# Layer-1 routed expert blocks: hidden width 176 split as 128 + 48 instead of 88 + 88, across weight layout, gate/up matmuls, activation, product and down projection

A Trainium2 kernel in raw Bass, reviewed for correctness before it was run.

## The reference

~~~python
import numpy as np
import jax
import jax.numpy as jnp
def _softmax(x, axis=-1):
    return jax.nn.softmax(x, axis=axis)
def _gelu(x):
    return jax.nn.gelu(x, approximate=True)
def _silu(x):
    return jax.nn.silu(x)
def _sigmoid(x):
    return jax.nn.sigmoid(x)
def _layernorm(x, axis=-1, eps=1e-05):
    m = jnp.mean(x, axis=axis, keepdims=True)
    v = jnp.var(x, axis=axis, keepdims=True)
    return (x - m) / jnp.sqrt(v + eps)
def _scatter_add(tgt, idx, src, axis=0):
    return tgt.at[idx].add(src)
def _segment_sum(src, seg, n):
    return jax.ops.segment_sum(src, seg, n)
kernel_name = 'mk_seq_postln_d2_jaxref_r8_69c835'
def setup_inputs(seed: int=0):
    np.random.seed(seed)
    _w = jnp.asarray
    def _L0_attn_setup():
        import jax, jax.numpy as jnp
        import numpy as np
        import math
        D_MODEL = 256
        N_HEADS = 16
        D_HEAD = 128
        BATCH = 2
        SEQ = 256
        key = jax.random.key(seed)
        ks = jax.random.split(key, 5)
        std = 0.02
        x = jax.random.normal(ks[0], (BATCH, SEQ, D_MODEL), dtype=jnp.float32)
        W_Q = std * jax.random.normal(ks[1], (N_HEADS, D_HEAD, D_MODEL), dtype=jnp.float32)
        W_K = std * jax.random.normal(ks[2], (N_HEADS, D_HEAD, D_MODEL), dtype=jnp.float32)
        W_V = std * jax.random.normal(ks[3], (N_HEADS, D_HEAD, D_MODEL), dtype=jnp.float32)
        W_O = std * jax.random.normal(ks[4], (N_HEADS, D_MODEL, D_HEAD), dtype=jnp.float32)
        return {'x': x, 'W_Q': W_Q, 'W_K': W_K, 'W_V': W_V, 'W_O': W_O}
    _L0_attn_in = _L0_attn_setup()
    def _L0_ffn_setup():
        import jax, jax.numpy as jnp
        import numpy as np
        HID = 256
        N_EXP = 32
        F_EXP = 96
        TOP_K = 6
        F_SH = 192
        B, S = (1, 128)
        key = jax.random.key(seed)
        ks = jax.random.split(key, 8)
        s = 0.02
        return {'hidden_states': jax.random.normal(ks[0], (B, S, HID), dtype=jnp.float32), 'gate_w': jax.random.normal(ks[1], (HID, N_EXP), dtype=jnp.float32) * s, 'wg': jax.random.normal(ks[2], (N_EXP, HID, F_EXP), dtype=jnp.float32) * s, 'wu': jax.random.normal(ks[3], (N_EXP, HID, F_EXP), dtype=jnp.float32) * s, 'wd': jax.random.normal(ks[4], (N_EXP, F_EXP, HID), dtype=jnp.float32) * s, 'sg': jax.random.normal(ks[5], (HID, F_SH), dtype=jnp.float32) * s, 'su': jax.random.normal(ks[6], (HID, F_SH), dtype=jnp.float32) * s, 'sd': jax.random.normal(ks[7], (F_SH, HID), dtype=jnp.float32) * s}
    _L0_ffn_in = _L0_ffn_setup()
    def _L1_attn_setup():
        import jax, jax.numpy as jnp
        import numpy as np
        B_, S, H = (2, 256, 256)
        E = 2 * H
        P = 64
        NH = E // P
        N = 64
        G = 1
        K = 4
        CS = 32
        CONV_DIM = E + 2 * G * N
        PROJ = E + CONV_DIM + NH
        EPS = 1e-06
        def segment_sum(a):
            l = a.shape[-1]
            a_exp = jnp.broadcast_to(a[..., None], (*a.shape, l))
            a_exp = jnp.where(jnp.tril(jnp.ones((l, l), bool), -1), a_exp, 0.0)
            s = jnp.cumsum(a_exp, axis=-2)
            return jnp.where(jnp.tril(jnp.ones((l, l), bool), 0), s, -jnp.inf)
        key = jax.random.key(seed)
        ks = jax.random.split(key, 8)
        s = 0.02
        return {'x': jax.random.normal(ks[0], (B_, S, H), jnp.float32), 'in_proj_w': jax.random.normal(ks[1], (PROJ, H), jnp.float32) * s, 'conv_w': jax.random.normal(ks[2], (CONV_DIM, K), jnp.float32) * s, 'conv_b': jnp.zeros((CONV_DIM,), jnp.float32), 'dt_bias': jax.random.uniform(ks[3], (NH,), jnp.float32, 0.0, 1.0), 'A_log': jnp.log(jax.random.uniform(ks[4], (NH,), jnp.float32, 1.0, 16.0)), 'D': jnp.ones((NH,), jnp.float32), 'norm_w': jnp.ones((E,), jnp.float32), 'out_proj_w': jax.random.normal(ks[5], (H, E), jnp.float32) * s}
    _L1_attn_in = _L1_attn_setup()
    def _L1_ffn_setup():
        import jax, jax.numpy as jnp
        import numpy as np
        H = 256
        I = 176
        E = 16
        G = 4
        TOPK_GROUP = 2
        K = 4
        SI = 2 * I
        SCALE = 1.0
        NORM = True
        B, S = (4, 64)
        def _swiglu(h):
            g, u = jnp.split(h, 2, axis=-1)
            return jax.nn.silu(g) * u
        def _combine_weights(xt, gate_w):
            T = xt.shape[0]
            scores = jax.nn.softmax(xt @ gate_w.T, axis=-1)
            group_scores = scores.reshape(T, G, E // G).max(axis=-1)
            _, gidx = jax.lax.top_k(group_scores, TOPK_GROUP)
            gmask = jnp.zeros((T, G), bool).at[jnp.arange(T)[:, None], gidx].set(True)
            emask = jnp.repeat(gmask, E // G, axis=1)
            masked = jnp.where(emask, scores, 0.0)
            w, eidx = jax.lax.top_k(masked, K)
            if NORM:
                w = w / (w.sum(-1, keepdims=True) + 1e-20)
            w = w * SCALE
            return jnp.zeros((T, E), xt.dtype).at[jnp.arange(T)[:, None], eidx].add(w)
        key = jax.random.key(seed)
        ks = jax.random.split(key, 6)
        sc = lambda fan_in: 1.0 / np.sqrt(fan_in)
        return {'x': jax.random.normal(ks[0], (B, S, H), jnp.float32), 'gate_w': jax.random.normal(ks[1], (E, H), jnp.float32) * sc(H), 'expert_up_w': jax.random.normal(ks[2], (E, 2 * I, H), jnp.float32) * sc(H), 'expert_down_w': jax.random.normal(ks[3], (E, H, I), jnp.float32) * sc(I), 'shared_up_w': jax.random.normal(ks[4], (2 * SI, H), jnp.float32) * sc(H), 'shared_down_w': jax.random.normal(ks[5], (H, SI), jnp.float32) * sc(SI)}
    _L1_ffn_in = _L1_ffn_setup()
    _d = {'L0_attn_x': _L0_attn_in['x'], 'L0_attn_W_Q': _L0_attn_in['W_Q'], 'L0_attn_W_K': _L0_attn_in['W_K'], 'L0_attn_W_V': _L0_attn_in['W_V'], 'L0_attn_W_O': _L0_attn_in['W_O'], 'L0_ffn_gate_w': _L0_ffn_in['gate_w'], 'L0_ffn_wg': _L0_ffn_in['wg'], 'L0_ffn_wu': _L0_ffn_in['wu'], 'L0_ffn_wd': _L0_ffn_in['wd'], 'L0_ffn_sg': _L0_ffn_in['sg'], 'L0_ffn_su': _L0_ffn_in['su'], 'L0_ffn_sd': _L0_ffn_in['sd'], 'L1_attn_in_proj_w': _L1_attn_in['in_proj_w'], 'L1_attn_conv_w': _L1_attn_in['conv_w'], 'L1_attn_conv_b': _L1_attn_in['conv_b'], 'L1_attn_dt_bias': _L1_attn_in['dt_bias'], 'L1_attn_A_log': _L1_attn_in['A_log'], 'L1_attn_D': _L1_attn_in['D'], 'L1_attn_norm_w': _L1_attn_in['norm_w'], 'L1_attn_out_proj_w': _L1_attn_in['out_proj_w'], 'L1_ffn_gate_w': _L1_ffn_in['gate_w'], 'L1_ffn_expert_up_w': _L1_ffn_in['expert_up_w'], 'L1_ffn_expert_down_w': _L1_ffn_in['expert_down_w'], 'L1_ffn_shared_up_w': _L1_ffn_in['shared_up_w'], 'L1_ffn_shared_down_w': _L1_ffn_in['shared_down_w']}
    _x0 = _d['L0_attn_x']
    _d['L0_attn_x'] = jax.random.normal(jax.random.fold_in(jax.random.key(seed), 1), (8, 256, 256), dtype=_x0.dtype)
    del _x0
    return _d
def reference(L0_attn_x, L0_attn_W_Q, L0_attn_W_K, L0_attn_W_V, L0_attn_W_O, L0_ffn_gate_w, L0_ffn_wg, L0_ffn_wu, L0_ffn_wd, L0_ffn_sg, L0_ffn_su, L0_ffn_sd, L1_attn_in_proj_w, L1_attn_conv_w, L1_attn_conv_b, L1_attn_dt_bias, L1_attn_A_log, L1_attn_D, L1_attn_norm_w, L1_attn_out_proj_w, L1_ffn_gate_w, L1_ffn_expert_up_w, L1_ffn_expert_down_w, L1_ffn_shared_up_w, L1_ffn_shared_down_w):
    def _L0_attn_ref(x, W_Q, W_K, W_V, W_O):
        import jax, jax.numpy as jnp
        import numpy as np
        import math
        D_MODEL = 256
        N_HEADS = 16
        D_HEAD = 128
        BATCH = 2
        SEQ = 256
        d_head = W_Q.shape[1]
        seq_len = x.shape[1]
        scale = 1.0 / math.sqrt(d_head)
        q = jnp.einsum('bsd,hed->bhse', x, W_Q)
        k = jnp.einsum('bsd,hed->bhse', x, W_K)
        v = jnp.einsum('bsd,hed->bhse', x, W_V)
        scores = jnp.einsum('bhse,bhme->bhsm', q, k) * scale
        causal = jnp.triu(jnp.ones((seq_len, seq_len), dtype=bool), k=1)
        scores = jnp.where(causal, jnp.float32(-1000000000.0), scores)
        pattern = jax.nn.softmax(scores, axis=-1)
        z = jnp.einsum('bhsm,bhme->bhse', pattern, v)
        out = jnp.einsum('bhse,hde->bsd', z, W_O)
        return out
    def _L0_ffn_ref(hidden_states, gate_w, wg, wu, wd, sg, su, sd):
        import jax, jax.numpy as jnp
        import numpy as np
        HID = 256
        N_EXP = 32
        F_EXP = 96
        TOP_K = 6
        F_SH = 192
        B, S = (1, 128)
        orig_shape = hidden_states.shape
        x = hidden_states.reshape(-1, HID)
        scores = jax.nn.sigmoid(x @ gate_w)
        topk_w, topk_i = jax.lax.top_k(scores, TOP_K)
        topk_w = topk_w / (jnp.sum(topk_w, axis=-1, keepdims=True) + 1e-20)
        combine = jnp.sum(jax.nn.one_hot(topk_i, N_EXP, dtype=topk_w.dtype) * topk_w[..., None], axis=1)
        g = jnp.einsum('td,edf->tef', x, wg)
        u = jnp.einsum('td,edf->tef', x, wu)
        act = jax.nn.silu(g) * u
        routed = jnp.einsum('tef,efd,te->td', act, wd, combine)
        routed = routed.reshape(orig_shape)
        shared = jax.nn.silu(hidden_states @ sg) * (hidden_states @ su) @ sd
        return routed + shared
    def _L1_attn_ref(x, in_proj_w, conv_w, conv_b, dt_bias, A_log, D, norm_w, out_proj_w):
        import jax, jax.numpy as jnp
        import numpy as np
        B_, S, H = (2, 256, 256)
        E = 2 * H
        P = 64
        NH = E // P
        N = 64
        G = 1
        K = 4
        CS = 32
        CONV_DIM = E + 2 * G * N
        PROJ = E + CONV_DIM + NH
        EPS = 1e-06
        def segment_sum(a):
            l = a.shape[-1]
            a_exp = jnp.broadcast_to(a[..., None], (*a.shape, l))
            a_exp = jnp.where(jnp.tril(jnp.ones((l, l), bool), -1), a_exp, 0.0)
            s = jnp.cumsum(a_exp, axis=-2)
            return jnp.where(jnp.tril(jnp.ones((l, l), bool), 0), s, -jnp.inf)
        b, s, _ = x.shape
        proj = x @ in_proj_w.T
        gate, hBC, dt = jnp.split(proj, [E, E + CONV_DIM], axis=-1)
        xp = jnp.pad(hBC, ((0, 0), (K - 1, 0), (0, 0)))
        conv = sum((xp[:, k:k + s, :] * conv_w[:, k] for k in range(K))) + conv_b
        hBC = jax.nn.silu(conv)
        h, Bm, Cm = jnp.split(hBC, [E, E + G * N], axis=-1)
        dt = jax.nn.softplus(dt + dt_bias)
        A = -jnp.exp(A_log)
        h = h.reshape(b, s, NH, P)
        Bm = jnp.tile(Bm.reshape(b, s, G, N), (1, 1, NH // G, 1))
        Cm = jnp.tile(Cm.reshape(b, s, G, N), (1, 1, NH // G, 1))
        pad = -s % CS
        D_res = D[:, None] * jnp.pad(h, ((0, 0), (0, pad), (0, 0), (0, 0)))
        h = h * dt[..., None]
        A_d = A * dt
        def chunk(t):
            t = jnp.pad(t, ((0, 0), (0, pad)) + ((0, 0),) * (t.ndim - 2))
            return t.reshape(b, -1, CS, *t.shape[2:])
        hc, Ac, Bc, Cc = (chunk(h), chunk(A_d), chunk(Bm), chunk(Cm))
        Ac = jnp.transpose(Ac, (0, 3, 1, 2))
        A_cs = jnp.cumsum(Ac, axis=-1)
        L = jnp.exp(segment_sum(Ac))
        Gm = jnp.einsum('bclhn,bcshn->bclsh', Cc, Bc)
        M = Gm * jnp.transpose(L, (0, 2, 3, 4, 1))
        Y_diag = jnp.einsum('bclsh,bcshp->bclhp', M, hc)
        decay = jnp.exp(A_cs[..., -1:] - A_cs)
        Bdec = Bc * jnp.transpose(decay, (0, 2, 3, 1))[..., None]
        states = jnp.einsum('bclhn,bclhp->bchpn', Bdec, hc)
        states = jnp.concatenate([jnp.zeros_like(states[:, :1]), states], axis=1)
        A_last = jnp.pad(A_cs[..., -1], ((0, 0), (0, 0), (1, 0)))
        dchunk = jnp.transpose(jnp.exp(segment_sum(A_last)), (0, 3, 2, 1))
        new_states = jnp.einsum('bzjh,bzhpn->bjhpn', dchunk, states)
        states = new_states[:, :-1]
        sdo = jnp.exp(A_cs)
        Y_off = jnp.einsum('bclhn,bchpn->bclhp', Cc, states) * jnp.transpose(sdo, (0, 2, 3, 1))[..., None]
        y = (Y_diag + Y_off).reshape(b, -1, NH, P) + D_res
        y = y[:, :s].reshape(b, s, E)
        yf = y * jax.nn.silu(gate)
        var = jnp.mean(yf * yf, axis=-1, keepdims=True)
        yn = norm_w * (yf * jax.lax.rsqrt(var + EPS))
        return yn @ out_proj_w.T
    def _L1_ffn_ref(x, gate_w, expert_up_w, expert_down_w, shared_up_w, shared_down_w):
        import jax, jax.numpy as jnp
        import numpy as np
        H = 256
        I = 176
        E = 16
        G = 4
        TOPK_GROUP = 2
        K = 4
        SI = 2 * I
        SCALE = 1.0
        NORM = True
        B, S = (4, 64)
        def _swiglu(h):
            g, u = jnp.split(h, 2, axis=-1)
            return jax.nn.silu(g) * u
        def _combine_weights(xt, gate_w):
            T = xt.shape[0]
            scores = jax.nn.softmax(xt @ gate_w.T, axis=-1)
            group_scores = scores.reshape(T, G, E // G).max(axis=-1)
            _, gidx = jax.lax.top_k(group_scores, TOPK_GROUP)
            gmask = jnp.zeros((T, G), bool).at[jnp.arange(T)[:, None], gidx].set(True)
            emask = jnp.repeat(gmask, E // G, axis=1)
            masked = jnp.where(emask, scores, 0.0)
            w, eidx = jax.lax.top_k(masked, K)
            if NORM:
                w = w / (w.sum(-1, keepdims=True) + 1e-20)
            w = w * SCALE
            return jnp.zeros((T, E), xt.dtype).at[jnp.arange(T)[:, None], eidx].add(w)
        Bq, Sq, _ = x.shape
        xt = x.reshape(-1, H)
        cw = _combine_weights(xt, gate_w)
        out = jnp.zeros_like(xt)
        for e in range(E):
            a = _swiglu(xt @ expert_up_w[e].T)
            out = out + cw[:, e:e + 1] * (a @ expert_down_w[e].T)
        out = out + _swiglu(xt @ shared_up_w.T) @ shared_down_w.T
        return out.reshape(Bq, Sq, H)
    x = L0_attn_x
    x = _layernorm(x + _L0_attn_ref(x, L0_attn_W_Q, L0_attn_W_K, L0_attn_W_V, L0_attn_W_O), axis=-1)
    x = _layernorm(x + _L0_ffn_ref(x, L0_ffn_gate_w, L0_ffn_wg, L0_ffn_wu, L0_ffn_wd, L0_ffn_sg, L0_ffn_su, L0_ffn_sd), axis=-1)
    x = _layernorm(x + _L1_attn_ref(x, L1_attn_in_proj_w, L1_attn_conv_w, L1_attn_conv_b, L1_attn_dt_bias, L1_attn_A_log, L1_attn_D, L1_attn_norm_w, L1_attn_out_proj_w), axis=-1)
    x = _layernorm(x + _L1_ffn_ref(x, L1_ffn_gate_w, L1_ffn_expert_up_w, L1_ffn_expert_down_w, L1_ffn_shared_up_w, L1_ffn_shared_down_w), axis=-1)
    return x
_drawn_inputs = setup_inputs
def setup_inputs(seed=0):
    import zlib
    import numpy as np
    out = dict(_drawn_inputs(seed))
    spreads = {'L1_attn_conv_b': (0.0, 0.1), 'L1_attn_D': (1.0, 0.2), 'L1_attn_norm_w': (1.0, 0.2)}
    factors = {'L0_attn_W_Q': 4.271,
     'L0_attn_W_K': 4.769,
     'L0_ffn_gate_w': 4.82,
     'L0_ffn_wg': 3.934,
     'L0_ffn_wu': 4.467,
     'L0_ffn_wd': 4.152,
     'L1_attn_dt_bias': 5.722,
     'L1_attn_A_log': 8.0}
    for name, (base, spread) in spreads.items():
        noise = np.random.default_rng([zlib.crc32(name.encode()), seed]).standard_normal(out[name].shape)
        drawn = base * np.exp(spread * noise) if base else spread * noise
        out[name] = jnp.asarray(drawn.astype(out[name].dtype))
    for name, factor in factors.items():
        out[name] = (out[name] * factor).astype(out[name].dtype)
    return out
~~~

## The kernel before

This version passed the check below.

Parts that the change does not touch are left out, as marked.

~~~python
from collections import namedtuple
from contextlib import ExitStack
import concourse.bass as bass
from concourse import mybir
F32 = mybir.dt.float32
F32R = mybir.dt.float32r
I32 = mybir.dt.int32
ALU = mybir.AluOpType
ACT = mybir.ActivationFunctionType
AX = mybir.AxisListType
P = 128
BATCH, SEQ, D = 8, 256, 256
T = BATCH * SEQ
TILES = T // P
DC = D // P
BANK = 512
LN_EPS = 1e-5
QUAD = 4
QUADS = TILES // QUAD
HEADS, DH = 16, 128
HG = 2
GROUPS = HEADS // HG
PAIRS = BATCH // 2
UNITS = PAIRS * HG * 2
JOBS = 2 * HG + 2
WQ, WK, WV, WO = 0, HG * DC * DH, 2 * HG * DC * DH, 3 * HG * DC * DH
WA = 3 * HG * DC * DH + HG * D
MASKED = -1e9 * DH ** 0.5
SCALE = DH ** -0.5
SEL = 40
OUT = -1e30
SENTINEL = -2e30
TAKEN = -3e30
L0 = dict(layer=0, experts=32, width=96, shared=192, top=6, rows=32, reuse=3)
L1 = dict(layer=1, experts=16, width=176, shared=352, top=4, groups=4, top_groups=2, rows=16, reuse=11)
LAYERS = L0, L1
# ... lines 37 to 40 left out
E, NH, HP, NS, TAPS = 512, 8, 64, 64, 4
EJ = E // P
CJ = EJ + 1
PT = 2 * SEQ
SSM_EPS = 1e-6
ROW = 3 * P
TOP_BYTES = 32512
IN_JOBS = 10
PART = 256
IN_ITEM = L0["tiles"]
L1_ITEM = IN_ITEM + -(-IN_JOBS // 3)
SPLITS = 8
ITEMS = SPLITS * (GROUPS - 1)
assert L1_ITEM + L1["tiles"] <= ITEMS
LAG = 2
HALF = P // 2
ROUTED_QUADS = range(3)
def tiles_of(f, q):
    return f["lead"] if f is L1 and q in ROUTED_QUADS else f["tiles"]
STEP_LIST = [(f, q, j) for f in LAYERS for q in range(QUADS) for j in range(tiles_of(f, q))]
STEPS = len(STEP_LIST)
# ... lines 62 to 70 left out
def packed(s):
    f, _, j = step(s)
    return f["shared"] % P == HALF and j == f["shared"] // P
def ups(s):
    return sum(not packed(i) for i in range(s + 1))
def rows_of(s):
    return slice(HALF, P) if packed(s) else slice(0, P)
def combed(s):
    return sum(not shared(i) for i in range(s + 1))
def comb_blocks():
    for f in LAYERS:
        for q in range(QUADS):
            for m in range(f["combs"] if tiles_of(f, q) > f["lead"] else 0):
                s0 = first_step(f, q) + f["lead"] + m * f["reuse"]
                yield f, q, m, s0, s0 + f["reuse"] - 1
COMBS = list(comb_blocks())
def comb_block(s):
    f, q, j = step(s)
    return (QUADS * L0["combs"] if f is L1 else 0) + (q - (len(ROUTED_QUADS) if f is L1 else 0)) * f["combs"] + (j - f["lead"]) // f["reuse"]
def comb_landed(k):
    return sum(16 * (P // COMBS[i][0]["rows"]) for i in range(k % 2, k + 1, 2))
NORM0 = None, 1, 10, 19
ROUTED_TILES = QUAD * len(ROUTED_QUADS)
SLOT = L1["experts"]
TOP = L1["top"]
WIDTH = L1["width"]
PIECE = WIDTH // 2
BLOCK = 128
BLOCK_BITS = 7
REGION = ROUTED_TILES * P
BLOCKS = (REGION * TOP + SLOT * (BLOCK - 1)) // BLOCK
SPARE = BLOCKS - REGION * TOP // BLOCK
LAST_ROW = SLOT * REGION + (SPARE - 1) * BLOCK
UP = 2 * WIDTH
BW = DC * UP + D
ZERO_ROWS = 1280
ZEROED = 3
XS_ROWS = ZERO_ROWS * ZEROED * (GROUPS - 1)
assert LAST_ROW + BLOCK <= XS_ROWS and BLOCKS <= P
XB_RING, BW_RING, OUT_RING = 4, 4, 4
assert XB_RING == PAIRS
assert REGION == 3 * 512 and all(v * 171 >> 9 == v // 3 for v in range((LAST_ROW >> 9) + 1))
def region_of(row):
    return ((row >> 9) * 171) >> 9
Tick = namedtuple("Tick", "gate high down block")
BREAK = first_step(L1, len(ROUTED_QUADS))
HOLD, PAUSES = 1, 4
HELD = first_step(L1, ROUTED_QUADS[-1])
def dense_ticks(a, b):
    at = lambda s: s if a <= s < b else None
    return [Tick(at(s), at(s - 1), at(s - LAG), None) for s in range(a, b + LAG)]
IDLE = Tick(None, None, None, None)
TICKS = dense_ticks(0, HELD) + [IDLE] * HOLD + dense_ticks(HELD, BREAK) + [IDLE] * PAUSES + [Tick(None, None, None, n) for n in range(BLOCKS)] \
# ... lines 124 to 126 left out
QUAD_ROWS = QUAD * TOP
PAIRS_OF = QUAD_ROWS // 2
SCATTERED = {0: [78 + v for v in range(QUAD_ROWS)], 1: [100 + 3 * v // 4 for v in range(QUAD_ROWS)], 2: [113 + v // 3 for v in range(QUAD_ROWS)]}
UNITS_IN = 4
UNITS_OUT = PAIRS_OF * len(ROUTED_QUADS)
COMBINED = [K0 + 2 + 3 * u // 4 for u in range(UNITS_OUT)]
NORM3 = [COMBINED[PAIRS_OF * (q + 1) - 1] + 1 for q in ROUTED_QUADS]
STORED = [n + 3 for n in NORM3]
WEIGHED = {0: B0 + 12, 1: B0 + 18, 2: B0 + 24}
PAIR_SLOTS = 34
NORM, END = -6, 58
FRONT = tuple(PAIR_SLOTS * p for p in range(PAIRS - 1))
MARKS = (NORM, 28), (0, 33), (9, 41), (28, 54), (34, 58), (43, 66), (62, 80), (68, 84), (77, 91), (96, 103), (104, 107), (109, 109), (115, 111), (120, 113), \
    (FRONT[-1] + END, 115)
LAST_MARKS = (NORM, 106), (-2, 108), (0, 113), (8, 118), (16, B0), (END, B0 + 48)
def ticks_of_slots(marks):
    at = {}
    for (v, n), (w, m) in zip(marks, marks[1:]):
        for g in range(v, w):
            at[g] = n + (g - v) * (m - n) // (w - v)
    return at
SLOTS_AT = {}
for _g, _i in sorted(ticks_of_slots(MARKS).items()):
    for _p, _front in enumerate(FRONT):
        SLOTS_AT.setdefault(_i, []).append((_p, _g - _front))
for _o, _i in sorted(ticks_of_slots(LAST_MARKS).items()):
# ... lines 153 to 155 left out
def program(nc, x_rows, x_cols, attn_w, l0_gate, l1_gate, w_all, l1_w, ssm_cols, out_w, out):
    with ExitStack() as ctx:
        def sem(name):
            return ctx.enter_context(nc.semaphore(name))
        def dram(name, shape):
            return nc.dram_tensor(name, shape, F32, kind="Internal").ap()
# ... lines 162 to 169 left out
        class Region:
            def __init__(self, at):
                self.at = at
            def __call__(self, name, shape, dt=F32):
                size = 4
                for n in shape[1:]:
                    size *= n
                t = nc.alloc_sbuf_tensor_at(name, shape, dt, offset=self.at)
                self.at += -(-size // 64) * 64
                assert self.at <= nc.sbuf_usable_end, (name, self.at)
                return t
# ... lines 181 to 191 left out
        psum = ctx.enter_context(nc.psum_tensor("psum", [P, 8, BANK], F32))
        x_loaded = sem("x_loaded")
        const_ready = sem("const_ready")
        ZEROS, TABLES, SENTINELS = 5, 11, 14
# ... lines 196 to 221 left out
        S_BANK, PT_BANK, Z_BANK, O_BANK, QKV_BANK = 0, 2, 3, 4, 6
# ... lines 223 to 255 left out
        GU_RING, D_RING = 3, 3
# ... lines 257 to 276 left out
        IN_RING, DECAY_RING, MIXES = 3, 2, 4
# ... lines 278 to 308 left out
        bw_last = tables("bw_last", [P, BW_RING, D])
        assert tables.at <= top_at, (tables.at, top_at)
        w_split = dram("w_split", [ITEMS, P, 3 * 2 * PART])
        xs = dram("xs", [XS_ROWS, D])
        os = dram("os", [BLOCKS * BLOCK, D])
        comb_dram = [dram(f"l{i}_comb_dram", [f["experts"], T]) for i, f in enumerate(LAYERS)]
        decay_dram = dram("decay_dram", [PAIRS, NH, 2 * ROW])
        raw_loaded, split_stored = ([sem(f"{n}{i}") for i in range(2)] for n in ("raw_loaded", "split_stored"))
# ... lines 317 to 325 left out
        COUNTS, TURNED_ROWS = len(ROUTED_QUADS) + 1, len(ROUTED_QUADS) + 2
        SUMS = len(ROUTED_QUADS) + 1
        scattered = [sem(f"scattered{q}") for q in ROUTED_QUADS]
        bw_loaded = [sem(f"bw_loaded{i}") for i in range(BW_RING)]
        b_stored = [sem(f"b_stored{i}") for i in range(2)]
        xb_turned, xbT_ready, gu_ready, b_gated_ready, bt_ready = (sem(n) for n in ("xb_turned", "xbT_ready", "gu_ready", "b_gated_ready", "bt_ready"))
        b_down_done, b_copied = sem("b_down_done"), sem("b_copied")
        og_loaded = [sem(f"og_loaded{i}") for i in range(UNITS_IN)]
# ... lines 334 to 355 left out
        G_BANK, U_BANK, Y_BANK = 0, 1, 2
        TURN_BANK, GU_BANK, DOWN_BANK = 0, 1, 3
        A_BANK, B_BANK, C_BANK, D_BANK = 4, 5, 6, 7
        RANK_AT, COUNT_AT, ROWS_AT = P, 2 * P, 2 * P + SLOT
        LAST_UNIT = GROUPS * UNITS
        LAST_OUT = GROUPS * 2 * PAIRS
        tap = lambda j, k: cols[:, j * (TAPS + 1) + k:j * (TAPS + 1) + k + 1]
        at = CJ * (TAPS + 1)
        skip_col = lambda j: cols[:, at + j:at + j + 1]
        norm_col = lambda j: cols[:, at + EJ + j:at + EJ + j + 1]
        dt_bias, a_log = cols[0:NH, at + 2 * EJ:at + 2 * EJ + 1], cols[0:NH, at + 2 * EJ + 1:at + 2 * EJ + 2]
        JOB_DT, JOB_BC, JOB_H, JOB_G = 0, 1, 2, 6
        CONV_OF = {JOB_BC: EJ, **{JOB_H + j: j for j in range(EJ)}}
        def chain(out_ap, pairs, start=True, stop=True, **kw):
            for n, (w, m) in enumerate(pairs):
                last = nc.tensor.matmul(out_ap, w, m, start=start and n == 0, stop=stop and n == len(pairs) - 1, **kw)
            return last
        def per_row(t):
            return t.rearrange("p (i a) -> p i a", a=1)
        def norm_banks(n, q):
            if n == 0:
                return C_BANK, D_BANK
            if n == 1:
                return A_BANK, B_BANK
            return D_BANK, D_BANK
        def gu_bank(n):
            return GU_BANK + n % 2
        def up_w(n, c, i):
            at = c * UP + i * PIECE
            return bw[:, n % BW_RING, at:at + PIECE]
        def down_w(n, i):
            return bw_last[0:PIECE, n % BW_RING, :] if i else bw[0:PIECE, n % BW_RING, DC * UP:BW]
        def unit_rows(u):
            return u // (TOP // 2), (2 * (u % (TOP // 2)), 2 * (u % (TOP // 2)) + 1)
        def gate_banks(layer):
            return (D_BANK, D_BANK, D_BANK) if layer else (C_BANK, D_BANK, C_BANK)
        def proj_bank(k):
            if k >= JOB_G:
                return (A_BANK, B_BANK)[(k - JOB_G) % 2]
            return (A_BANK, B_BANK)[k % 2]
        def hT_bank(t):
            return (A_BANK, B_BANK)[t % 2]
        def in_job(k):
            return IN_ITEM + k // 3, k % 3
        def blocks_stored(eng):
            pairs = -(-BLOCKS // 2)
            for i in range(2):
# ... lines 403 to 405 left out
        def _(sp):
# ... lines 407 to 413 left out
            def zero(n):
                by_part = xs.rearrange("(n p r) d -> n p (r d)", p=P, r=ZERO_ROWS // P)
                dst = by_part[n] if isinstance(n, int) else by_part[bass.ds(n, 1)].rearrange("a p w -> p (a w)")
                sp.dma_start(dst.rearrange("p (a w) -> p a w", w=BANK), zeros[:].to_broadcast([P, ZERO_ROWS // P * D // BANK, BANK])) \
                    .then_inc(xs_zeroed, 16)
            def splits(g):
# ... lines 420 to 437 left out
            sp.dma_start(x[:], x_rows.rearrange("(i p) d -> p i d", p=P)).then_inc(x_loaded, 16)
            for i, g in enumerate((l0_gate, l1_gate)):
                sp.dma_start(gate_w[i]["raw"][:], g.rearrange("p c e -> p (c e)")).then_inc(gate_loaded, 16)
            for k in range(2):
# ... lines 442 to 507 left out
                    if n == 0:
                        sp.wait_ge(rows_known, 1)
                    while len(rows_of) > 1:
                        del rows_of[next(iter(rows_of))]
                    _, rows_of[key] = nc.values_load_multi_w_load_instructions(
                        rows_at[0:1, key * 8:key * 8 + 8], engines=[mybir.EngineType.SP], min_val=0, max_val=LAST_ROW,
                        skip_runtime_bounds_check_because="a sum over all experts of rows that exist, whoever chose what")
                return rows_of[key][n % 8]
            def weights_load(n):
                row = first_row_of(n)
                if n == 0:
                    sp.wait_ge(down_done, BREAK)
                wait(sp, b_down_done, n - BW_RING + 1)
                w = l1_w[bass.ds(region_of(row), 1)].rearrange("a p w -> p (a w)")
                sp.dma_start(bw[:, n % BW_RING, 0:BW], w[:, 0:BW]).then_inc(bw_loaded[n % BW_RING], 16)
                sp.dma_start(bw_last[0:PIECE, n % BW_RING, :], w[0:PIECE, BW:BW + D]).then_inc(bw_loaded[n % BW_RING], 16)
            def rows_load(n):
                row = first_row_of(n)
                if n == 0:
                    for q in ROUTED_QUADS:
                        sp.wait_ge(scattered[q], 16 * QUAD_ROWS)
                wait(sp, xb_turned, n - XB_RING + 1)
                sp.dma_start(xb[:, n % XB_RING, :], xs[bass.ds(row, BLOCK)]).then_inc(tokens_loaded[n % XB_RING], 16)
            def block_store(n):
                i, pair = n % 2, n // 2
                if i == 0 and n < BLOCKS - 1:
                    return
                a = n - i
                sp.wait_ge(b_copied, n + 1)
                sp.dma_start(os[a * BLOCK:(n + 1) * BLOCK].rearrange("(i p) d -> p i d", p=P),
                             b_out[:, 2 * (pair % 2):2 * (pair % 2) + i + 1, :]).then_inc(b_stored[pair % 2], 16)
            gu_load(0)
            gu_load(1)
            for i, t in enumerate(TICKS):
                s = t.gate
                if t.block is not None:
                    n = t.block
                    if n + XB_RING < BLOCKS:
                        rows_load(n + XB_RING)
                    if n + BW_RING - 1 < BLOCKS:
                        weights_load(n + BW_RING - 1)
                    if n >= 1:
                        block_store(n - 1)
# ... lines 551 to 562 left out
                for p, o in slots_at(i):
# ... lines 564 to 573 left out
                    if o == 54 and p not in ROUTED_QUADS:
                        comb_store(L1, p)
                for k, (f, _, m, s0, _) in enumerate(COMBS):
                    if s == s0 - 2:
                        comb_load(k)
                if i == B0 - PAUSES:
                    for n in range(BW_RING - 1):
                        weights_load(n)
                if i == B0 - 1:
# ... lines 583 to 590 left out
        def _(pool):
# ... lines 592 to 596 left out
            pool.affine_select(out=causal[:, P:2 * P], in_=causal[:, P:2 * P], compare_op=ALU.is_ge, fill=MASKED,
                               base=0, pattern=[[-1, P]], channel_multiplier=1).then_inc(const_ready, 1)
            pool.memset(zeros[:], 0.0).then_inc(const_ready, 1)
            def low_part(g, part):
                pool.wait_ge(aw_hi_done, 4 * g + part + 1)
# ... lines 602 to 627 left out
            pool.iota(block_no[:], pattern=[[0, 1]], base=0, channel_multiplier=1, allow_small_or_imprecise_dtypes=True).then_inc(const_ready, 1)
            pool.iota(block_row[:], pattern=[[0, 1]], base=0, channel_multiplier=BLOCK, allow_small_or_imprecise_dtypes=True).then_inc(const_ready, 1)
            group(0)
            with pool.Fori(1, GROUPS - 1) as g:
# ... lines 632 to 701 left out
        def _(act):
# ... lines 703 to 794 left out
            def gate(s):
                act.wait_ge(g_ready, s + 1)
                wait(act, t_ready, s - 1)
                to = rows_of(s)
                act.activation(gated[to, s % 2, :], psum[0:to.stop - to.start, G_BANK, :], ACT.Silu).then_inc(gated_ready, 1)
            def high(s):
                if shared(s):
# ... lines 802 to 829 left out
            def conv_silu(p, k):
                i = CONV_OF[k]
                act.wait_ge(taps_done, CJ * p + k - JOB_BC + 1)
                act.activation(conv[:, i, :], conv[:, i, :], ACT.Silu).then_inc(conv_ready, 1)
            def gram_copy(p, b):
                act.wait_ge(gram_ready, 2 * p + b + 1)
                wait(act, mix_ready, NH * p)
                act.activation(gram[:, b], psum[:, C_BANK, 0:ROW], ACT.Copy).then_inc(gram_copied, 1)
            def gate_silu(p, w):
                act.wait_ge(proj_ready, IN_JOBS * p + JOB_G + w + 1)
                wait(act, y_ready, EJ * p + w)
                act.activation(silu_gate[:], psum[:, proj_bank(JOB_G + w), :], ACT.Silu).then_inc(silu_gate_ready, 1)
            def square_and_high(p, j):
                act.wait_ge(y_ready, EJ * p + j + 1)
                if j == 0:
                    wait(act, sum_ready, p)
                    act.activation(square_sum[:], y[:], ACT.Square).then_inc(square_ready, 1)
                else:
                    wait(act, square_added, (EJ - 1) * p + j - 1)
                    act.activation(square[:], y[:], ACT.Square).then_inc(square_ready, 1)
                wait(act, out_ready, 2 * p)
                act.activation(y_hi[:, j, :], y[:], ACT.Copy).then_inc(y_hi_ready, 1)
            def block_turned(n):
                act.wait_ge(xb_turned, n + 1)
                if n >= 2:
                    act.wait_ge(gu_ready, n - 1)
                act.activation(xbT[:, n % 2].rearrange("p c t -> p (c t)"), psum[:, TURN_BANK, 0:DC * BLOCK], ACT.Copy).then_inc(xbT_ready, 1)
            def block_gate(n):
                h = slice(0, PIECE)
                act.wait_ge(gu_ready, n + 1)
                wait(act, bt_ready, n - 1)
                act.activation(b_gated[h, n % 2, :], psum[h, gu_bank(n), 0:2 * BLOCK], ACT.Silu).then_inc(b_gated_ready, 1)
            def block_copy(n):
                act.wait_ge(b_down_done, n + 1)
                pair, i = n // 2, n % 2
                if i == 0:
                    wait(act, b_stored[pair % 2], 16 * (pair // 2))
                act.activation(b_out[:, 2 * (pair % 2) + i, :], psum[:, DOWN_BANK, 0:D], ACT.Copy).then_inc(b_copied, 1)
            for i, t in enumerate(TICKS):
                if t.block == 0:
                    act.wait_ge(down_done, BREAK)
                    block_turned(0)
                    block_turned(1)
                    block_gate(0)
                if t.block is not None:
                    n = t.block
                    if n + 2 < BLOCKS:
# ... lines 877 to 931 left out
        def _(dve):
# ... lines 933 to 1115 left out
            def rows_placed(q):
                tiles = slice(QUAD * q, QUAD * (q + 1))
                of = place[:, tiles, :]
                dve.wait_ge(rank_ready, COUNTS if q == ROUTED_QUADS[-1] else q + 1)
                dve.tensor_tensor(of, psum[:, D_BANK, RANK_AT:RANK_AT + QUAD * SLOT].rearrange("p (i e) -> p i e", e=SLOT),
                                  region_start[:].rearrange("p (a e) -> p a e", a=1).to_broadcast([P, QUAD, SLOT]), ALU.add).then_inc(rank_read, 1)
                dve.wait_ge(rank_read, q + 1)
                chained(dve.tensor_tensor(of, of, mask[:, tiles, :], ALU.mult))
# ... lines 1124 to 1127 left out
            def table():
                bank = psum[:, D_BANK, :]
                chained(dve.tensor_scalar(count_i[:], bank[:, COUNT_AT:COUNT_AT + SLOT], float(BLOCK - 1), None, ALU.add))
                chained(dve.tensor_scalar(blocks_i[:], count_i[:], BLOCK_BITS, None, ALU.logical_shift_right))
                chained(dve.tensor_copy(blocks_f[:], blocks_i[:]))
                chained(dve.tensor_tensor_scan(blocks_sum[:], ones[:, 0:SLOT], blocks_f[:], 0.0, ALU.mult, ALU.add))
                chained(dve.tensor_tensor(jump[:], blocks_sum[:], blocks_f[:], ALU.subtract))
                chained(dve.scalar_tensor_tensor(shift[:], jump[:], float(BLOCK), region_start[:], ALU.mult, ALU.subtract))
                chained(dve.tensor_scalar(jump[:], blocks_f[:], -float(BLOCK), float(REGION), ALU.mult, ALU.add))
                chained(dve.scalar_tensor_tensor(jump[:], blocks_sum[:], block_no[:, 0:1], jump[:], ALU.is_le, ALU.mult))
                chained(dve.tensor_reduce(first_row[:], jump[:], AX.X, ALU.add))
# ... lines 1139 to 1142 left out
            def rows_back(q):
                tiles = slice(QUAD * q, QUAD * (q + 1))
                of = place[:, tiles, :]
                chained(dve.scalar_tensor_tensor(of, of, 1.0, shift[:].rearrange("p (a e) -> p a e", a=1).to_broadcast([P, QUAD, SLOT]), ALU.add, ALU.add))
                chained(dve.tensor_tensor(of, of, mask[:, tiles, :], ALU.mult))
                for u in range(QUAD * q, QUAD * (q + 1)):
# ... lines 1149 to 1151 left out
            def weights_of(q):
                tiles = slice(QUAD * q, QUAD * (q + 1))
                for i in range(QUAD):
                    u = QUAD * q + i
                    last = dve.tensor_tensor(hits[:, i], place[:, u, :].rearrange("p (a e) -> p a e", a=1).to_broadcast([P, TOP, SLOT]),
                                             per_row(places[:, u, 0:TOP]).to_broadcast([P, TOP, SLOT]), ALU.is_equal)
                chained(last)
                for i in range(QUAD):
                    u = QUAD * q + i
                    last = dve.tensor_tensor(hits[:, i], hits[:, i], share[:, u, :].rearrange("p (a e) -> p a e", a=1).to_broadcast([P, TOP, SLOT]), ALU.mult)
                chained(last)
                dve.tensor_reduce(mix_of[:, tiles, 0:TOP], hits[:], AX.X, ALU.add).then_inc(weighed, 1)
                dve.wait_ge(weighed, q + 1)
            def combine_rows(u):
                tile, ks = unit_rows(u)
                to = x[:, tile, :]
                dve.wait_ge(og_loaded[u % UNITS_IN], 32 * (u // UNITS_IN + 1))
                for j, k in enumerate(ks):
                    ins = dve.scalar_tensor_tensor(to, og[:, u % UNITS_IN, j * D:(j + 1) * D], mix_of[:, tile, k:k + 1], to, ALU.mult, ALU.add)
                    if j == 0:
                        chained(ins)
                ins.then_inc(combined, 1)
                dve.wait_ge(combined, u + 1)
            def block_act(n):
                h = slice(0, PIECE)
                dve.wait_ge(b_gated_ready, n + 1)
                wait(dve, b_down_done, n - 1)
                dve.tensor_tensor(b_act[h, n % 2, :], psum[h, gu_bank(n), 2 * BLOCK:4 * BLOCK], b_gated[h, n % 2, :], ALU.mult).then_inc(bt_ready, 1)
            def combine(s):
                if s == BREAK + L1["lead"]:
                    dve.wait_ge(comb_done, combed(BREAK))
                dve.wait_ge(t_ready, s + 1)
                dve.wait_ge(comb_loaded[comb_block(s) % 2], comb_landed(comb_block(s)))
                dve.tensor_tensor(act_sb[:, s % 2, :], act_sb[:, s % 2, :], comb[:, comb_block(s) % 2, :], ALU.mult).then_inc(comb_done, 1)
            def activate(s):
                if not packed(s):
                    dve.wait_ge(u_ready, ups(s))
                dve.wait_ge(gated_ready, s + 1)
                wait(dve, act_lo_ready, s - 1)
                r = rows_of(s)
                dve.tensor_tensor(act_sb[r, s % 2, :], psum[r, G_BANK if packed(s) else U_BANK, :], gated[r, s % 2, :], ALU.mult).then_inc(t_ready, 1)
            def low_half(s):
                dve.wait_ge(act_hi_ready, s + 1)
# ... lines 1195 to 1394 left out
        def _(pe):
            def qkv_job(g, bp, j):
# ... lines 1397 to 1405 left out
                if j < 2 * HG:
                    w0 = (WK if j % 2 else WQ) + j // 2 * DC * DH
                    pairs = []
                    for c in range(DC):
                        w = slice(w0 + c * DH, w0 + (c + 1) * DH)
                        m = slice(bp * BANK, (bp + 1) * BANK)
                        pairs += passes(aw_hi[:, w], aw_lo[:, w], xT_hi[:, c, m], xT_lo[:, c, m])
                    chain(bank, pairs).then_inc(qkv_ready, 1)
                else:
                    for i in range(2):
# ... lines 1416 to 1466 left out
            def gate_logits(f, q):
# ... lines 1468 to 1471 left out
                for c in range(DC):
                    t, w = slice(q * BANK, (q + 1) * BANK), slice(c * e, (c + 1) * e)
                    pairs += passes(hi[:, w], lo[:, w], xT_hi[:, c, t], xT_lo[:, c, t])
                chain(psum[0:e, gate_banks(f["layer"])[0], :], pairs).then_inc(logitT_ready, 1)
            def gate_logits_turn(f, q):
                gi, e = QUADS * f["layer"] + q, f["experts"]
# ... lines 1478 to 1481 left out
            def rank(q):
# ... lines 1483 to 1485 left out
                u = slice(QUAD * q, QUAD * (q + 1))
                chain(to, ((ones[:], prefix[:, u, :]), (before[:], mask[:, u, :]))).then_inc(rank_ready, 1)
            def count():
                pe.matmul(psum[:, D_BANK, COUNT_AT:COUNT_AT + SLOT], ones[:], prefix[:, ROUTED_TILES, :], start=True, stop=True) \
# ... lines 1490 to 1529 left out
            group(GROUPS - 1, False, True)
            def gate_up(s):
                f, q, j = step(s)
                pe.wait_ge(gu_loaded[s % GU_RING], 16 * (s // GU_RING) + 16)
# ... lines 1534 to 1540 left out
                for i, bank, ready in ((0, G_BANK, g_ready), (1, U_BANK, u_ready))[:1 if packed(s) else 2]:
# ... lines 1542 to 1544 left out
                    for c in range(DC):
                        w, t = slice(c * P, (c + 1) * P), slice(q * BANK, (q + 1) * BANK)
                        pairs += passes(gu_w[:, s % GU_RING, i, 0, w], gu_w[:, s % GU_RING, i, 1, w], xT_hi[:, c, t], xT_lo[:, c, t])
                    chain(psum[:, bank, :], pairs).then_inc(ready, 1)
            def down(s):
                f, q, j = step(s)
                last_tile = j == f["tiles"] - 1
# ... lines 1552 to 1566 left out
            def project(p, k):
# ... lines 1568 to 1570 left out
                for c in range(DC):
                    w = slice(c * P, (c + 1) * P)
                    pairs += passes(in_w[:, n % IN_RING, 0, w], in_w[:, n % IN_RING, 1, w], xT_hi[:, c, part], xT_lo[:, c, part])
                chain(psum[:, proj_bank(k), :], pairs).then_inc(proj_ready, 1)
            def turn_steps(p):
                pe.wait_ge(dt_ready, p + 1)
# ... lines 1577 to 1599 left out
            def products(p, hd):
# ... lines 1601 to 1606 left out
                for b in range(2):
                    n = HP if hd % 2 else 2 * HP
                    c = slice(hd // 2 * 2 * HP, hd // 2 * 2 * HP + n)
                    to = psum[0:n, C_BANK, b * SEQ:(b + 1) * SEQ]
                    pe.matmul(to, h_tok[:, 2 * b, c], mix[:, g % MIXES, b, 0:SEQ], start=True, stop=False, skip_group_check=True)
# ... lines 1612 to 1621 left out
            def project_out(p, b):
# ... lines 1623 to 1627 left out
                for i in range(2):
                    s = slice((2 * b + i) * P, (2 * b + i + 1) * P)
                    pairs = []
                    for j in range(EJ):
                        pairs += passes(y_hi[:, j, s], y_lo[:, j, s], ow_hi[:, j, :], ow_lo[:, j, :])
                    last = chain(psum[:, (D_BANK, C_BANK)[b], i * D:(i + 1) * D], pairs)
                last.then_inc(out_ready, 1)
            def block_turn(n):
                pe.wait_ge(tokens_loaded[n % XB_RING], 16 * (n // XB_RING) + 32)
                wait(pe, xbT_ready, n)
                for c in range(DC):
                    last = pe.transpose(psum[:, TURN_BANK, c * BLOCK:(c + 1) * BLOCK], xb[:, n % XB_RING, c * P:(c + 1) * P], ident[:])
                last.then_inc(xb_turned, 1)
            def block_gate_up(n):
                pe.wait_ge(xbT_ready, n + 1)
                pe.wait_ge(bw_loaded[n % BW_RING], 32 * (n // BW_RING) + 32)
                wait(pe, bt_ready, n - 1)
                for i in range(4):
                    last = chain(psum[0:PIECE, gu_bank(n), i * P:(i + 1) * P], [(up_w(n, c, i), xbT[:, n % 2, c, :]) for c in range(DC)])
                last.then_inc(gu_ready, 1)
            def block_down(n):
                pe.wait_ge(bt_ready, n + 1)
                wait(pe, b_copied, n)
                chain(psum[:, DOWN_BANK, 0:D], [(b_act[0:PIECE, n % 2, i * BLOCK:(i + 1) * BLOCK], down_w(n, i)) for i in range(2)]) \
                    .then_inc(b_down_done, 1)
            for i, t in enumerate(TICKS):
                if t.block == 0:
                    pe.wait_ge(gated_ready, BREAK)
                    pe.wait_ge(t_ready, BREAK)
                    pe.wait_ge(y_added, 2 * (QUADS + len(ROUTED_QUADS)))
                    block_turn(0)
                    block_turn(1)
                    block_gate_up(0)
                if t.block is not None:
                    n = t.block
                    if n + 2 < BLOCKS:
                        block_turn(n + 2)
                    if n + 1 < BLOCKS:
                        block_gate_up(n + 1)
                    block_down(n)
                if t.gate == BREAK:
                    pe.wait_ge(xbT_ready, BLOCKS)
                    pe.wait_ge(bt_ready, BLOCKS)
                if t.gate is not None:
                    gate_up(t.gate)
                if t.down == BREAK:
                    pe.wait_ge(b_copied, BLOCKS)
                if t.down is not None:
                    down(t.down)
                for q in range(1, QUADS):
                    o = i - NORM0[q]
# ... lines 1679 to 1761 left out
def lay_out(inputs):
    import numpy as np
    a = {n: np.asarray(v) for n, v in inputs.items()}
    x = a["L0_attn_x"].reshape(T, D)
    def heads(w):
        return w.reshape(GROUPS, HG, DH, DC, P).transpose(0, 4, 1, 3, 2)
    q, k = (heads(a[f"L0_attn_W_{n}"]).reshape(GROUPS, P, -1) for n in "QK")
    v = heads(a["L0_attn_W_V"]).transpose(0, 1, 3, 2, 4).reshape(GROUPS, P, -1)
    o = a["L0_attn_W_O"].reshape(GROUPS, HG, D, DH).transpose(0, 3, 1, 2).reshape(GROUPS, P, -1)
    attn_w = np.concatenate([q, k, v, o], axis=2)
    def hidden_order(f):
        order = np.full((f["tiles"], P), f["hidden"])
        order[:f["lead"]].reshape(-1)[:f["shared"]] = np.arange(f["shared"])
        p = np.arange(P)
        for j in range(f["tiles"] - f["lead"]):
            m, r = divmod(j, f["reuse"])
            order[f["lead"] + j] = f["shared"] + (m * (P // f["rows"]) + p // f["rows"]) * f["width"] + r * f["rows"] + p % f["rows"]
        return order
    def hidden_tiles(gate, up, down, f):
        f = dict(f, hidden=f["shared"] + f["experts"] * f["width"])
        order, n = hidden_order(f), f["tiles"]
        gate, up = (np.pad(w, ((0, 0), (0, 1)))[:, order] for w in (gate, up))
        down = np.pad(down, ((0, 1), (0, 0)))[order]
        if f["shared"] % P == HALF:
            j = f["shared"] // P
            gate[:, j, HALF:] = up[:, j, :HALF]
            down[j, HALF:] = down[j, :HALF]
        gate, up = (w.reshape(DC, P, n, P).transpose(2, 1, 0, 3).reshape(n, P, PART) for w in (gate, up))
        return np.concatenate([gate, up, down], axis=2)
    def cols(w):
        return w.transpose(1, 0, 2).reshape(D, -1)
    l0_w = hidden_tiles(np.concatenate([a["L0_ffn_sg"], cols(a["L0_ffn_wg"])], 1),
                        np.concatenate([a["L0_ffn_su"], cols(a["L0_ffn_wu"])], 1),
                        np.concatenate([a["L0_ffn_sd"], a["L0_ffn_wd"].reshape(-1, D)], 0), L0)
    up = a["L1_ffn_expert_up_w"].transpose(0, 2, 1)
    sh = a["L1_ffn_shared_up_w"].T
    w, s = L1["width"], L1["shared"]
    l1_all = hidden_tiles(np.concatenate([sh[:, :s], cols(up[:, :, :w])], 1),
                        np.concatenate([sh[:, s:], cols(up[:, :, w:])], 1),
                        np.concatenate([a["L1_ffn_shared_down_w"].T, a["L1_ffn_expert_down_w"].transpose(0, 2, 1).reshape(-1, D)], 0), L1)
    l1_w = np.zeros((-(-LAST_ROW // REGION) + 1, P, BW + D), x.dtype)
    l1_w[:SLOT, :, :DC * UP] = up.reshape(SLOT, DC, P, UP).transpose(0, 2, 1, 3).reshape(SLOT, P, -1)
    down = a["L1_ffn_expert_down_w"].transpose(0, 2, 1)
    l1_w[:SLOT, :PIECE, DC * UP:] = down.reshape(SLOT, 2, PIECE, D).transpose(0, 2, 1, 3).reshape(SLOT, PIECE, -1)
    rows = lambda w: w.reshape(DC, P, -1).transpose(1, 0, 2)
    pw = a["L1_attn_in_proj_w"]
    def tile(w, n):
        return np.pad(w, ((0, n * P - w.shape[0]),) + ((0, 0),) * (w.ndim - 1))
    cut = [E, 2 * E, 2 * E + NS, 2 * E + 2 * NS]
    g_, h_, b_, c_, d_ = np.split(pw, cut)
    in_w = np.concatenate([tile(d_, 1), b_, c_, h_, g_, np.zeros((2 * P, D), pw.dtype)])
    in_w = in_w.reshape(-1, 3, P, DC, P).transpose(0, 4, 1, 3, 2).reshape(-1, P, 3 * PART)
    pad = np.zeros((ITEMS - L1_ITEM - L1["tiles"], P, 3 * PART), pw.dtype)
    w_all = np.concatenate([l0_w, in_w, l1_all, pad])
    conv = np.concatenate([a["L1_attn_conv_w"], a["L1_attn_conv_b"][:, None]], 1)
    conv = conv.reshape(CJ, P, TAPS + 1).transpose(1, 0, 2).reshape(P, -1)
    per = lambda v: np.ascontiguousarray(v.reshape(EJ, P).T)
    ssm_cols = np.concatenate([conv, per(np.repeat(a["L1_attn_D"], HP)), per(a["L1_attn_norm_w"]),
                               tile(a["L1_attn_dt_bias"][:, None], 1), tile(a["L1_attn_A_log"][:, None], 1)], 1)
    out_w = a["L1_attn_out_proj_w"].T.reshape(EJ, P, D).transpose(1, 0, 2)
    out = dict(x_rows=x, x_cols=x.T, attn_w=attn_w, l0_gate=rows(a["L0_ffn_gate_w"]), l1_gate=rows(a["L1_ffn_gate_w"].T),
               w_all=w_all, l1_w=l1_w, ssm_cols=ssm_cols, out_w=out_w)
    return {n: np.ascontiguousarray(v) for n, v in out.items()}
def kernel(**inputs):
    import concourse.bacc as bacc
# ... lines 1827 to 1829 left out
    aps = {n: nc.dram_tensor(n, v.shape, mybir.dt.from_np(v.dtype), kind="ExternalInput").ap() for n, v in arrays.items()}
    out = nc.dram_tensor("out", (T, D), F32, kind="ExternalOutput").ap()
    program(nc, **aps, out=out)
    result = run_bass_kernel_spmd(nc, [arrays], core_ids=[0])
    return result.results[0]["out"].reshape(BATCH, SEQ, D)
~~~

## The change

The routed expert blocks split their 176 hidden units into a full 128-row piece and a 48-row remainder. The gate remainder and the up remainder share one third matmul output, on rows 0–47 and rows 64–111, so each block needs three gate/up chains instead of four. ScalarE moves the remainder's gate onto rows 64–111, where VectorE multiplies it with the up half. The down projection contracts 128 rows and then the 48 rows at partition 64, and the host layout of `l1_w` follows the same order.

~~~diff
--- before.py
+++ after.py
@@ -93,16 +93,18 @@
 ROUTED_TILES = QUAD * len(ROUTED_QUADS)
 SLOT = L1["experts"]
 TOP = L1["top"]
 WIDTH = L1["width"]
-PIECE = WIDTH // 2
 BLOCK = 128
 BLOCK_BITS = 7
 REGION = ROUTED_TILES * P
 BLOCKS = (REGION * TOP + SLOT * (BLOCK - 1)) // BLOCK
 SPARE = BLOCKS - REGION * TOP // BLOCK
 LAST_ROW = SLOT * REGION + (SPARE - 1) * BLOCK
-UP = 2 * WIDTH
+REST = WIDTH - P
+UP = 2 * P + HALF + REST
+PIECES = (0, P), (P, 2 * P), (2 * P, UP)
+LAST_ROWS = slice(HALF, HALF + REST)
 BW = DC * UP + D
 ZERO_ROWS = 1280
 ZEROED = 3
 XS_ROWS = ZERO_ROWS * ZEROED * (GROUPS - 1)
@@ -380,12 +382,12 @@
             return D_BANK, D_BANK
         def gu_bank(n):
             return GU_BANK + n % 2
         def up_w(n, c, i):
-            at = c * UP + i * PIECE
-            return bw[:, n % BW_RING, at:at + PIECE]
+            a, b = PIECES[i]
+            return bw[:, n % BW_RING, c * UP + a:c * UP + b]
         def down_w(n, i):
-            return bw_last[0:PIECE, n % BW_RING, :] if i else bw[0:PIECE, n % BW_RING, DC * UP:BW]
+            return bw_last[LAST_ROWS, n % BW_RING, :] if i else bw[:, n % BW_RING, DC * UP:BW]
         def unit_rows(u):
             return u // (TOP // 2), (2 * (u % (TOP // 2)), 2 * (u % (TOP // 2)) + 1)
         def gate_banks(layer):
             return (D_BANK, D_BANK, D_BANK) if layer else (C_BANK, D_BANK, C_BANK)
@@ -519,9 +521,9 @@
                     sp.wait_ge(down_done, BREAK)
                 wait(sp, b_down_done, n - BW_RING + 1)
                 w = l1_w[bass.ds(region_of(row), 1)].rearrange("a p w -> p (a w)")
                 sp.dma_start(bw[:, n % BW_RING, 0:BW], w[:, 0:BW]).then_inc(bw_loaded[n % BW_RING], 16)
-                sp.dma_start(bw_last[0:PIECE, n % BW_RING, :], w[0:PIECE, BW:BW + D]).then_inc(bw_loaded[n % BW_RING], 16)
+                sp.dma_start(bw_last[LAST_ROWS, n % BW_RING, :], w[LAST_ROWS, BW:BW + D]).then_inc(bw_loaded[n % BW_RING], 16)
             def rows_load(n):
                 row = first_row_of(n)
                 if n == 0:
                     for q in ROUTED_QUADS:
@@ -854,12 +856,12 @@
                 if n >= 2:
                     act.wait_ge(gu_ready, n - 1)
                 act.activation(xbT[:, n % 2].rearrange("p c t -> p (c t)"), psum[:, TURN_BANK, 0:DC * BLOCK], ACT.Copy).then_inc(xbT_ready, 1)
             def block_gate(n):
-                h = slice(0, PIECE)
                 act.wait_ge(gu_ready, n + 1)
                 wait(act, bt_ready, n - 1)
-                act.activation(b_gated[h, n % 2, :], psum[h, gu_bank(n), 0:2 * BLOCK], ACT.Silu).then_inc(b_gated_ready, 1)
+                act.activation(b_gated[:, n % 2, 0:BLOCK], psum[:, gu_bank(n), 0:BLOCK], ACT.Silu)
+                act.activation(b_gated[LAST_ROWS, n % 2, BLOCK:2 * BLOCK], psum[0:REST, gu_bank(n), 2 * BLOCK:3 * BLOCK], ACT.Silu).then_inc(b_gated_ready, 1)
             def block_copy(n):
                 act.wait_ge(b_down_done, n + 1)
                 pair, i = n // 2, n % 2
                 if i == 0:
@@ -1172,12 +1174,13 @@
                         chained(ins)
                 ins.then_inc(combined, 1)
                 dve.wait_ge(combined, u + 1)
             def block_act(n):
-                h = slice(0, PIECE)
                 dve.wait_ge(b_gated_ready, n + 1)
                 wait(dve, b_down_done, n - 1)
-                dve.tensor_tensor(b_act[h, n % 2, :], psum[h, gu_bank(n), 2 * BLOCK:4 * BLOCK], b_gated[h, n % 2, :], ALU.mult).then_inc(bt_ready, 1)
+                dve.tensor_tensor(b_act[:, n % 2, 0:BLOCK], psum[:, gu_bank(n), BLOCK:2 * BLOCK], b_gated[:, n % 2, 0:BLOCK], ALU.mult)
+                dve.tensor_tensor(b_act[LAST_ROWS, n % 2, BLOCK:2 * BLOCK], psum[LAST_ROWS, gu_bank(n), 2 * BLOCK:3 * BLOCK],
+                                  b_gated[LAST_ROWS, n % 2, BLOCK:2 * BLOCK], ALU.mult).then_inc(bt_ready, 1)
             def combine(s):
                 if s == BREAK + L1["lead"]:
                     dve.wait_ge(comb_done, combed(BREAK))
                 dve.wait_ge(t_ready, s + 1)
@@ -1641,15 +1644,15 @@
             def block_gate_up(n):
                 pe.wait_ge(xbT_ready, n + 1)
                 pe.wait_ge(bw_loaded[n % BW_RING], 32 * (n // BW_RING) + 32)
                 wait(pe, bt_ready, n - 1)
-                for i in range(4):
-                    last = chain(psum[0:PIECE, gu_bank(n), i * P:(i + 1) * P], [(up_w(n, c, i), xbT[:, n % 2, c, :]) for c in range(DC)])
+                for i, (a, b) in enumerate(PIECES):
+                    last = chain(psum[0:b - a, gu_bank(n), i * P:(i + 1) * P], [(up_w(n, c, i), xbT[:, n % 2, c, :]) for c in range(DC)])
                 last.then_inc(gu_ready, 1)
             def block_down(n):
                 pe.wait_ge(bt_ready, n + 1)
                 wait(pe, b_copied, n)
-                chain(psum[:, DOWN_BANK, 0:D], [(b_act[0:PIECE, n % 2, i * BLOCK:(i + 1) * BLOCK], down_w(n, i)) for i in range(2)]) \
+                chain(psum[:, DOWN_BANK, 0:D], [(b_act[(slice(0, P), LAST_ROWS)[i], n % 2, i * BLOCK:(i + 1) * BLOCK], down_w(n, i)) for i in range(2)]) \
                     .then_inc(b_down_done, 1)
             for i, t in enumerate(TICKS):
                 if t.block == 0:
                     pe.wait_ge(gated_ready, BREAK)
@@ -1799,11 +1802,16 @@
     l1_all = hidden_tiles(np.concatenate([sh[:, :s], cols(up[:, :, :w])], 1),
                         np.concatenate([sh[:, s:], cols(up[:, :, w:])], 1),
                         np.concatenate([a["L1_ffn_shared_down_w"].T, a["L1_ffn_expert_down_w"].transpose(0, 2, 1).reshape(-1, D)], 0), L1)
     l1_w = np.zeros((-(-LAST_ROW // REGION) + 1, P, BW + D), x.dtype)
-    l1_w[:SLOT, :, :DC * UP] = up.reshape(SLOT, DC, P, UP).transpose(0, 2, 1, 3).reshape(SLOT, P, -1)
+    gate_up = np.zeros((SLOT, D, UP), x.dtype)
+    for i, half in enumerate((up[:, :, :w], up[:, :, w:])):
+        gate_up[:, :, i * P:(i + 1) * P] = half[:, :, :P]
+        gate_up[:, :, 2 * P + i * HALF:2 * P + i * HALF + REST] = half[:, :, P:]
+    l1_w[:SLOT, :, :DC * UP] = gate_up.reshape(SLOT, DC, P, UP).transpose(0, 2, 1, 3).reshape(SLOT, P, -1)
     down = a["L1_ffn_expert_down_w"].transpose(0, 2, 1)
-    l1_w[:SLOT, :PIECE, DC * UP:] = down.reshape(SLOT, 2, PIECE, D).transpose(0, 2, 1, 3).reshape(SLOT, PIECE, -1)
+    l1_w[:SLOT, :, DC * UP:BW] = down[:, :P]
+    l1_w[:SLOT, LAST_ROWS, BW:] = down[:, P:]
     rows = lambda w: w.reshape(DC, P, -1).transpose(1, 0, 2)
     pw = a["L1_attn_in_proj_w"]
     def tile(w, n):
         return np.pad(w, ((0, n * P - w.shape[0]),) + ((0, 0),) * (w.ndim - 1))
~~~

## The check

The check is the build for the chip, then a run in the instruction-level simulator with its race detector on. The run must end, and the outputs must be finite and agree with the reference within bounds. The ways it can end:

A. it passes
B. a data race: two accesses to the same memory (SBUF, PSUM or DRAM) that nothing orders, a PSUM bank conflict among them
C. a semaphore race: a wait that different increments can meet, or an increment or clear that is not ordered with a wait and can change what the wait sees
D. deadlock or hang: instructions wait on each other for ever, whether the build finds the cycle, the simulator stops, or the run times out
E. NaN or inf turns up in an output or on the way
F. wrong values: finite, but they differ from the reference by more than the check allows
G. a read of memory that was never written or still holds another tile's data, or an access out of bounds
H. the build refuses the kernel: no space, an operand or instruction that the hardware rules do not allow, or a check of the builder such as low-precision accumulation
I. the chip stops the program with an error

## The review, before the run

**Constants.** `REST` = 48, `UP` = 128 + 128 + 64 + 48 = 368, `PIECES` = (0,128), (128,256), (256,368), `LAST_ROWS` = 64:112. `BW` grows from 960 to 736 + 256 = 992.

**Host layout.** `gate_up` puts gate[:128] at 0, up[:128] at 128, gate[128:] at 256:304 and up[128:] at 320:368, which ends exactly at `UP`. Columns 304:320 stay zero. The reshape to (SLOT, DC, P, UP) keeps `c * UP + a` as the column that `up_w` reads. `down[:, :P]` fills 736:992 on 128 rows. `down[:, P:]`, 48 rows, fills rows 64:112 from `BW` on. The DMA copies those rows to the same rows of `bw_last`. Regions past `SLOT` remain zero.

**PSUM contents.** The three chains write columns 0:128 and 128:256 on 128 rows, and 256:384 on 112 rows. ScalarE reads rows 0:48 and VectorE reads rows 64:112 of the third group, all written. Each chain finishes before the next one's start flag clears the bank's bits, so no open group loses its partial sum. The output is 384 columns, inside one bank.

**Product and contraction.** `b_gated[64:112]` holds the gate for hidden 128–175, and `psum[LAST_ROWS, ...]` holds up for the same units on the same rows. `b_act[64:112]` then meets `bw_last[64:112]`. The unwritten corner of `b_gated` and `b_act` (other rows, columns 128:256) is never read.

**Partition rules.** The ScalarE move from PSUM row 0 to SBUF row 64 has a precedent in `gate(s)`, with 64 rows. Forty-eight rows from 64 stay below 128. Both VectorE products use one PSUM and one SBUF input that start on the same row, so neither the two-PSUM-input limit nor the quadrant hang of the Trainium skill's VectorE page applies. The down matmul with K = 48 at row 64 is a 64-row tile position. Packed layer-0 tiles put their products on rows 64:128 too, though the body of `down` is not visible.

**Row tiles sharing a bank.** The first down matmul occupies all row groups and the second occupies rows from 64, so they overlap and are not two independent row tiles running together. They are consecutive members of one accumulation chain over the same output.

**Semaphores.** `b_gated_ready` and `bt_ready` still rise once per block, on the second instruction of each pair. The first instruction of each pair relies on in-order completion within its engine. `weights_of` already relies on that, chaining only the last of four writes to `hits`. `bw_loaded` still receives two DMAs of 16 against the wait of `32 * (n // BW_RING) + 32`.

**Reuse.**
- `gu_bank(n)` alternates banks 1 and 2. PE waits `bt_ready` ≥ n − 1, so block n − 2 has been read by VectorE, which itself waited for ScalarE.
- VectorE reads the bank only after both ScalarE reads, so the two do not collide.
- `b_gated` is guarded by `wait(act, bt_ready, n - 1)` and `b_act` by `wait(dve, b_down_done, n - 1)`. Both fit depth two.
- `bw` and `bw_last` are guarded by `wait(sp, b_down_done, n - BW_RING + 1)`, which covers ring depth 4.
- Rows 88–127 of banks 1 and 2 are newly touched. The waits at block 0 (`gated_ready`, `t_ready`, `y_added`) cover whole instructions, so they cover these rows too. The return to dense tiles waits for `bt_ready` = `BLOCKS`.

**Numerics.** The same fp32 sums run in another order, with no new rounding and no new source of NaN.

**Least trust.** The SBUF budget. The allocation of `bw` is not shown. The regions are packed by hand, and `assert tables.at <= top_at` would stop the build. A moved buffer could also land on one with a different lifetime. The narrow `UP`, 368 rather than 384, suggests space was counted. A leftover use of `PIECE` in a hidden line would also stop the build. The visible slices (`b_gated[h, ...]`, `b_act[0:PIECE, ...]`, `bw_last` with `P` rows) suggest full-height allocations that do not name it.

Chances: A 82%, B 5%, C 1%, D 1%, E 1%, F 2%, G 1%, H 6%, I 1%.

Forecast: A

## The result

The version passed the check. It also gave the right result on a Trainium2 chip.

## Why

**The third gate/up group.** `PIECES` ends with (256, 368), so `psum[0:b - a, gu_bank(n), i * P:(i + 1) * P]` fills rows 0 to 111 of columns 256 to 383. The layout line `gate_up[:, :, 2 * P + i * HALF:2 * P + i * HALF + REST] = half[:, :, P:]` puts gate units 128–175 on rows 0 to 47 and up units 128–175 on rows 64 to 111. ScalarE reads `psum[0:REST, ...]` and writes `b_gated[LAST_ROWS, ...]`; VectorE reads `psum[LAST_ROWS, ...]`. Gate and up of one hidden unit therefore meet on one row.

A step of `REST` in place of `HALF` in that layout line would have put the up rows at 48. VectorE would then have multiplied shifted units and, at the end, rows of zeros: finite but wrong values.

**The contraction.** Row 64 + k of `b_act` holds hidden unit 128 + k. On the host, `l1_w[:SLOT, LAST_ROWS, BW:] = down[:, P:]` gives the same row its down weight. The load keeps the row: `bw_last[LAST_ROWS, n % BW_RING, :], w[LAST_ROWS, BW:BW + D]`. Row 64 is also one of the array's legal starts, 0, 32, 64 and 96, as the Trainium skill's TensorE page lists them. If the DMA had still filled rows 0 to 87, rows 88 to 111 of `bw_last` would have reached the matmul without that block's weights.

**Two instructions, one increment.** `block_gate` and `block_act` each issue two instructions, and only the second carries `.then_inc`. Each engine is left to finish its two in order. With the increment on the first, VectorE could have read rows 64 to 111 of `b_gated` before ScalarE wrote them, and could have read the same bank while ScalarE still did. The run with the race detector accepted the order as written.

**Counts.** `BLOCKS` is 8176 // 128 = 63. `b_gated_ready`, `bt_ready` and `gu_ready` still rise once per block, so `pe.wait_ge(bt_ready, BLOCKS)` is still met. `bw_loaded` still gets two increments of 16 per block, against `32 * (n // BW_RING) + 32`.

**Bank reuse.** `gu_bank(n)` alternates between banks 1 and 2. `block_gate_up(n)` waits for `bt_ready` to reach n − 1, so the product of block n − 2 is done, and that product waited for both ScalarE reads of the same bank. Chains of block n + 1 go to the other bank. Within a bank the three chains follow one another, each starting with its own start flag on columns of its own, so clearing the bits costs no open sum.

**Unwritten corners.** Rows 0 to 63 and 112 to 127 of the second half of `b_gated` and `b_act` are not written by these functions. The down matmul takes `(slice(0, P), LAST_ROWS)[i]` of `b_act`, and the second product in `block_act` takes `LAST_ROWS` of `b_gated`, so they are not read.

**Space.** `BW` goes from 960 to 992. The build passed, so the weight ring fits. How much room was left is not shown.

**Not settled.** No timing is given, so the gain from six gate/up matmuls per block in place of eight is not shown. The slips above were not run.

## On a chip

A simulator pass alone leaves open whether the two increment-free first instructions finish before their partners on silicon, and whether PSUM accesses collide; the skill's PSUM page says a collision ends in an error status and can return wrong data. The printed result shows no sign of either in the reported case, since the version gave the right result on a Trainium2 chip; it does not prove the order, and other inputs and repeated runs are not shown.

## The review in hindsight

The forecast was right. The step that decided it was following the 48 remaining units by row through every stage: "holds the gate for hidden 128–175, and `psum[LAST_ROWS, ...]` holds up for the same units on the same rows", and then on to `bw_last[64:112]`. The count of one increment per block and the chain of waits behind `gu_bank(n)` answered the race and hang cases for the visible code.

One argument was thinner than it reads. For the paired instructions the review says that each "relies on in-order completion within its engine" and names `weights_of`. That is VectorE code, so it is a precedent for `block_act` but not for the two ScalarE activations in `block_gate`. No ScalarE precedent was cited; the skill's statement that both queues are strict FIFO would have been the better support, though it speaks of the queue and not of completion.

The place given least trust, the SBUF budget, turned out to fit. It could not be worked out from the visible allocations, and the review said so.

## What to carry to other kernels

When an uneven split moves part of a contraction to other partitions, follow one hidden unit by row number through host layout, DMA, matmul output, activation, product and the last matmul; all must agree. A matmul operand must start at row 0, 32, 64 or 96; check also that the moved part's row count is allowed from the start chosen. When one ScalarE or VectorE instruction becomes two, an increment on the first does not cover the second: keep the count per trip that the waits expect, and recheck what reads the first one's output. Two DMAs need an increment each, as on `bw_loaded`, since DMAs need not complete in the order of issue.
